# A change to a kernel

A Trainium2 kernel in raw Bass. Each change is traced through the code before it is run; then its result is given, and at the end why.

## The inputs

From the reference program:

~~~python
kernel_name = 'mk_metaformer_d1_conv_nchw256_r4_142b62'
_drawn_inputs = setup_inputs
def setup_inputs(seed: int=0):
    np.random.seed(seed)
    _w = jnp.asarray
    def _rec_inputs():
        import jax
        import jax.numpy as jnp
        _gk = jax.random.key(seed)
        x = -0.0003929 + 0.9999 * jax.random.normal(jax.random.fold_in(_gk, 1), (16, 64, 32, 32), jnp.float32)
        return x
    x = _rec_inputs()
    def _L0_conv_setup():
        import jax, jax.numpy as jnp
        import numpy as np
        from jax import lax
        DN = ('NCHW', 'OHWI', 'NCHW')
        key = jax.random.key(seed)
        k1, k2 = jax.random.split(key)
        N, C_IN, H, W, C_OUT, K = (16, 64, 32, 32, 64, 3)
        x = jax.random.normal(k1, (N, C_IN, H, W), dtype=jnp.float32)
        stdv = 1.0 / np.sqrt(C_IN * K * K)
        weight = jax.random.uniform(k2, (C_OUT, K, K, C_IN), dtype=jnp.float32, minval=-stdv, maxval=stdv)
        return {'x': x, 'weight': weight}
    _L0_conv_all = _L0_conv_setup()
    _L0_conv_in = {k: v for k, v in _L0_conv_all.items() if k in ('weight',)}
    del _L0_conv_all
    def _L0_ffn_setup():
        import math
        import jax, jax.numpy as jnp
        import numpy as np
        CAPACITY_FACTOR = 1.25
        TOP_K = 2
        LN_EPS = 1e-05
        def _layer_norm(x, gamma, beta):
            mu = jnp.mean(x, axis=-1, keepdims=True)
            var = jnp.var(x, axis=-1, keepdims=True)
            return (x - mu) * jax.lax.rsqrt(var + LN_EPS) * gamma + beta
        key = jax.random.key(seed)
        ks = jax.random.split(key, 4)
        B, S, D, F, E = (8, 1024, 64, 128, 8)
        x = jax.random.normal(ks[0], (B, S, D), dtype=jnp.float32)
        Wr = jax.random.normal(ks[1], (D, E), dtype=jnp.float32) / np.sqrt(D)
        br = jnp.zeros((E,), jnp.float32)
        W1 = jax.random.normal(ks[2], (E, D, F), dtype=jnp.float32) / np.sqrt(D)
        b1 = jnp.zeros((E, F), jnp.float32)
        W2 = jax.random.normal(ks[3], (E, F, D), dtype=jnp.float32) / np.sqrt(F)
        b2 = jnp.zeros((E, D), jnp.float32)
        gamma = jnp.ones((D,), jnp.float32)
        beta = jnp.zeros((D,), jnp.float32)
        return {'x': x, 'Wr': Wr, 'br': br, 'W1': W1, 'b1': b1, 'W2': W2, 'b2': b2, 'gamma': gamma, 'beta': beta}
    _L0_ffn_all = _L0_ffn_setup()
    _L0_ffn_in = {k: v for k, v in _L0_ffn_all.items() if k in ('Wr', 'br', 'W1', 'b1', 'W2', 'b2', 'gamma', 'beta')}
    del _L0_ffn_all
    return {'x': x, 'L0_conv_weight': _L0_conv_in['weight'], 'L0_ffn_Wr': _L0_ffn_in['Wr'], 'L0_ffn_br': _L0_ffn_in['br'], 'L0_ffn_W1': _L0_ffn_in['W1'], 'L0_ffn_b1': _L0_ffn_in['b1'], 'L0_ffn_W2': _L0_ffn_in['W2'], 'L0_ffn_b2': _L0_ffn_in['b2'], 'L0_ffn_gamma': _L0_ffn_in['gamma'], 'L0_ffn_beta': _L0_ffn_in['beta']}
def setup_inputs(seed=0):
    import zlib
    import numpy as np
    out = dict(_drawn_inputs(seed))
    spreads = {'L0_ffn_br': (0.0, 0.1),
     'L0_ffn_b1': (0.0, 0.8),
     'L0_ffn_b2': (0.0, 0.8),
     'L0_ffn_gamma': (1.0, 0.6),
     'L0_ffn_beta': (0.0, 0.8)}
    factors = {'L0_ffn_Wr': 8.0}
    for name, (base, spread) in spreads.items():
        noise = np.random.default_rng([zlib.crc32(name.encode()), seed]).standard_normal(out[name].shape)
        drawn = base * np.exp(spread * noise) if base else spread * noise
        out[name] = jnp.asarray(drawn.astype(out[name].dtype))
    for name, factor in factors.items():
        out[name] = (out[name] * factor).astype(out[name].dtype)
    return out
~~~

## The kernel

This version passes the check below. Parts that the changes do not touch are left out, as marked.

~~~python
from contextlib import ExitStack
import numpy as np
import concourse.bass as bass
from concourse import mybir
N_IMG, CH, H, W = 16, 64, 32, 32
TOK = H * W
PAIRS = N_IMG // 2
EXPERTS, FFN = 8, 128
HALF = TOK // 2
ROWS_HALF = H // 2
PW = W + 2
PADDED = (H + 2) * PW
REGIONS = 2 * PADDED
QUARTER = TOK // 4
EPS_LN = 1e-5
CAPACITY = float(-(-N_IMG * TOK * 5 // (4 * EXPERTS)))
RSTD_SCALE = 128.0
W1_SCALE = 64.0
C_CENTER, C_SUM, C_IOTA8, C_PART, C_EYE, C_ONES = 0, 128, 160, 168, 169, 185
C_LOAD = C_ONES + 128
C32 = C_LOAD + 16
C_NEGMEAN, C_SPREAD, C_ID16 = 0, 128, 640
C16 = C_ID16 + 64
WIDE, GROUPS = 2, PAIRS // 2
MAGIC = float(0x5F3759DF)
NEWTON_STEPS = 12
ZERO_OF = [0, 1, 1, 1, 2, 2, 2, 2]
# ... lines 28 to 46 left out
def metaformer(nc, x, conv_w, Wr, br, W1, b1, W2, b2, gamma, beta, const32, const16, out):
    F32, F16, I32, F8 = mybir.dt.float32, mybir.dt.float16, mybir.dt.int32, mybir.dt.float8e4
    ALU, ACT, AX = mybir.AluOpType, mybir.ActivationFunctionType, mybir.AxisListType
    LO, HI = slice(0, 64), slice(64, 128)
    IMG = (LO, HI)
    x_pairs = x.rearrange("(q b) c h w -> q (b c) (h w)", b=2)
    out_pairs = out.rearrange("(q b) c h w -> q (b c) (h w)", b=2)
    with ExitStack() as ctx:
        def sb(name, shape, dt=F32):
            return ctx.enter_context(nc.sbuf_tensor(name, shape, dt))
        def sem(name):
            return ctx.enter_context(nc.semaphore(name))
        xs = sb("xs", [128, PAIRS, TOK])
        us = sb("us", [128, PAIRS, TOK])
        conv16 = sb("conv16", [128, PAIRS, TOK], F16)
        split = sb("split", [128, PAIRS, 2, TOK], F16)
        signs = sb("signs", [128, PAIRS, REGIONS], F8)
# ... lines 64 to 67 left out
        sq = sb("sq", [128, WIDE, TOK])
# ... lines 69 to 72 left out
        rstd_s = sb("rstd_s", [128, 16, 32], F16)
        rstd_t = sb("rstd_t", [128, HALF], F16)
        c32 = sb("c32", [128, C32])
        c16 = sb("c16", [128, C16], F16)
# ... lines 77 to 91 left out
        gam = sb("gam", [128, 1])
        bet = sb("bet", [128, 1])
# ... lines 94 to 109 left out
        b1sel = sb("b1sel", [128, 32])
        b2sel = sb("b2sel", [128, PAIRS])
        ps = ctx.enter_context(nc.psum_tensor("ps", [128, 8, 512], F32))
        cen_ps = [ps[:, b:b + 2, :] for b in (0, 5, 2) + (0,) * (PAIRS - 3)]
        conv_ps = ps[:, 2:4, :]
        var_ps = ps[:, 4, :]
        spread_ps = [ps[:, b:b + 2, :] for b in (5,) * (PAIRS - 1) + (0,)]
        misc_ps = ps[:, 7, :]
        b1_ps = ps[:, 4, 0:32]
        b2_ps = ps[:, 7, 112:112 + PAIRS]
        hid_ps = (ps[:, 0:2, :], ps[:, 2:4, :])
        y_ps = ps[:, 5:7, :]
        spread2_ps = ps[:, 7, :]
        s_x = [sem(f"x_loaded{p}") for p in range(PAIRS)]
        s_c32 = sem("const32_loaded")
        s_c16c = sem("const16_loaded")
        s_cw = sem("conv_weights_loaded")
# ... lines 127 to 129 left out
        s_zero_v = sem("rstd_columns_zeroed")
# ... lines 131 to 136 left out
        s_w1l = sem("w1_low")
        s_w2c = sem("w2_steps")
        s_cen = sem("centred")
        s_sign = sem("signs_done")
        s_keep = sem("centred_kept")
        s_edge = sem("edge_products")
        s_prod0 = sem("first_products_done")
        s_prod = sem("products_done")
        s_stack = [sem(f"stacked{b}") for b in range(3)]
# ... lines 146 to 149 left out
        s_sq = sem("squares_done")
        s_var = sem("variances_done")
# ... lines 152 to 156 left out
        s_rt = sem("rstd_rows")
        s_sp = sem("rstd_spread")
        s_u = sem("tokens_done")
        s_uh = sem("token_high")
# ... lines 161 to 168 left out
        s_res = sem("residual_done")
        s_w2s = sem("w2_selected")
        s_up = sem("up_projected")
        s_gelu = sem("hidden_done")
        s_down = sem("down_projected")
        s_z = sem("mixture_centred")
        s_zr = sem("normalised")
        s_sp2 = sem("rstd_spread2")
        s_o = sem("output_done")
        s_out = sem("output_stored")
        block = ctx.enter_context(nc.Block())
        SIGN_AT = lambda b, p: signs[IMG[b], p, :]
        def padded(ap):
            return ap.rearrange("q (r c) -> q r c", c=PW)
        @block.sync
        def _(sp):
            for p in range(4):
                sp.dma_start(xs[:, p, :], x_pairs[p]).then_inc(s_x[p], 16)
            for b in range(2):
                sp.dma_start(w1f[IMG[b], :, :], W1.rearrange("e d f -> d e f")).then_inc(s_w1, 16)
# ... lines 189 to 201 left out
            def stack_own(p, b, regions):
                at = slice(PADDED * regions[0], PADDED * (regions[-1] + 1))
                sp.dma_start(stack[IMG[b], p % 3, b, at], signs[IMG[b], p, at]).then_inc(s_stack[p % 3], 16)
            def stack_pair(p):
                if p == 0:
                    sp.wait_ge(s_sign, 1)
                    for b in range(2):
                        stack_signs(0, b)
                        stack_own(0, b, (0,))
                    sp.wait_ge(s_prod0, 1)
                    for b in range(2):
                        stack_own(0, b, (1,))
                    return
                sp.wait_ge(s_prod, p)
                if p >= 3:
                    sp.wait_ge(s_conv, 2 * (p - 2))
                for b in range(2):
                    stack_own(p, b, (0, 1))
                    stack_signs(p, b)
            def split_pair(p):
                sp.wait_ge(s_ul, p + 1)
                for b in range(2):
                    sp.dma_start(split[IMG[b], p, b, :], uh[IMG[b], p % 2, :]).then_inc(s_split[p], 16)
                    sp.dma_start(split[IMG[1 - b], p, b, :], ul[IMG[b], p % 2, :]).then_inc(s_split[p], 16)
            for s in range(PAIRS + 5):
                if s < PAIRS:
                    stack_pair(s)
                    if s + 4 < PAIRS:
                        sp.dma_start(xs[:, s + 4, :], x_pairs[s + 4]).then_inc(s_x[s + 4], 16)
                if s >= 5:
                    split_pair(s - 5)
            for p in range(PAIRS):
                sp.wait_ge(s_o, p + 1)
                sp.dma_start(out_pairs[p], xs[:, p, :]).then_inc(s_out, 16)
            sp.wait_ge(s_out, 16 * PAIRS)
        @block.tensor
        def _(pe):
            def centre(p, h):
                if h == 0:
                    pe.wait_ge(s_x[p], 16)
                if p == 0:
                    pe.wait_ge(s_c32, 16)
                elif p >= 3 and h == 0:
                    pe.wait_ge(s_keep, p if p > 3 else 1)
                nc.tensor.matmul(cen_ps[p][:, h, :], c32[:, C_CENTER:C_CENTER + 128],
                                 xs[:, p, h * HALF:(h + 1) * HALF], start=True, stop=True).then_inc(s_cen, 1)
            def turn_conv_weights():
                pe.wait_ge(s_cw_ord, 6)
                pe.wait_ge(s_c16c, 16)
                tr = misc_ps[:, 0:384].bitcast(F16).rearrange("q (n o) -> q n o", o=64)
                n = 0
                for b in range(2):
                    for r in range(3):
                        for h in range(2):
                            mm = nc.tensor.transpose(tr[:, n, :], cwo[:, b, r, h, :, :].rearrange("o t i -> o (t i)"),
                                                     c16[0:64, C_ID16:C_ID16 + 64])
                            n += 1
                mm.then_inc(s_cw_tr, 1)
            def convolve(p):
                pe.wait_ge(s_stack[p % 3], 64 * (p // 3 + 1) + (32 if p % 3 == 0 else 0))
                if p == 0:
                    pe.wait_ge(s_cw_done, 1)
                    pe.wait_ge(s_keep, 3)
                for h in range(2):
                    if p >= 1:
                        pe.wait_ge(s_xc, 2 * (p - 1) + h + 1)
                    for r in range(3):
                        for t in range(2):
                            for b in range(2):
                                rows = padded(stack[:, p % 3, b, t * PADDED:(t + 1) * PADDED])
                                at = ROWS_HALF * h + r
                                mm = nc.tensor.matmul(conv_ps[IMG[b], h, :], cwT[:, b, r, t, :],
                                                      rows[:, at:at + ROWS_HALF, t:t + W],
                                                      start=(r == 0 and t == 0), stop=(r == 2 and t == 1),
                                                      skip_group_check=True)
                    mm.then_inc(s_conv, 1)
# ... lines 278 to 282 left out
                                          skip_group_check=True)
                    mm.then_inc(s_cc, 1)
            def variances(g):
                pairs = WIDE if g < GROUPS else 1
                pe.wait_ge(s_sq, WIDE * min(g + 1, GROUPS) + max(g + 1 - GROUPS, 0))
                if g >= 1:
                    pe.wait_ge(s_vt, g)
                run = pairs * QUARTER
                flat = sq[:].rearrange("q s n -> q (s n)")
                for j in range(4):
                    mm = nc.tensor.matmul(var_ps[32 * j:32 * j + 32, 0:run], c32[:, C_SUM:C_SUM + 32],
                                          flat[:, j * run:(j + 1) * run], start=True, stop=True)
                mm.then_inc(s_var, 1)
            def spread(p):
                if p % WIDE == 0:
                    pe.wait_ge(s_rt, p // WIDE + 1)
                if 1 <= p < PAIRS - 1:
                    pe.wait_ge(s_u, p)
                for h in range(2):
                    j = 2 * (p % WIDE) + h
                    mm = nc.tensor.matmul(spread_ps[p][:, h, :], c16[:, C_SPREAD + 128 * j:C_SPREAD + 128 * (j + 1)],
                                          rstd_t[:], start=True, stop=True)
                mm.then_inc(s_sp, 1)
            for p in range(3):
                centre(p, 0)
                centre(p, 1)
                if p == 0:
                    turn_conv_weights()
            for p in range(PAIRS):
                convolve(p)
                if p + 3 < PAIRS:
                    centre(p + 3, 0)
                centre_conv(p)
                if p + 3 < PAIRS:
                    centre(p + 3, 1)
                if p >= 3:
                    spread(p - 3)
                if p >= WIDE and p % WIDE == 0:
                    variances(p // WIDE - 1)
            spread(PAIRS - 3)
            variances(GROUPS - 1)
            spread(PAIRS - 2)
            spread(PAIRS - 1)
            pe.wait_ge(s_ublk, 3)
            nc.tensor.matmul(misc_ps[0:N_IMG, 0:8], ublk[:].rearrange("q b n -> q (b n)"), wr[:],
# ... lines 328 to 343 left out
            def up(p, k, b):
                u = 2 * (2 * p + k) + b
                e = pe.value_load(offs[0:1, 0, k * 16 + b * PAIRS + p:k * 16 + b * PAIRS + p + 1],
                                  min_val=0, max_val=(EXPERTS - 1) * 2 * FFN)
                if k == 0:
                    pe.wait_ge(s_split[p], 64)
                if u >= 2:
                    pe.wait_ge(s_gelu, u - 1)
                table = w1s[:].rearrange("q e s f -> q (e s f)")
                for h in range(2):
                    for part in range(2):
                        mm = nc.tensor.matmul(hid_ps[b][:, h, :], table[:, bass.ds(e + part * FFN, FFN)],
                                              split[:, p, b, h * HALF:(h + 1) * HALF],
                                              start=(part == 0), stop=(part == 1))
                mm.then_inc(s_up, 1)
            def down(p, k):
                pe.wait_ge(s_gelu, 2 * (2 * p + k) + 2)
                pe.wait_ge(s_w2s, 4 * p + 2 * k + 2)
                if k == 0 and p >= 1:
                    pe.wait_ge(s_z, p)
                for h in range(2):
                    for b in range(2):
                        mm = nc.tensor.matmul(y_ps[IMG[b], h, :], w2sel[:, k, b, p, :],
                                              hid[:, k, b, h * HALF:(h + 1) * HALF],
                                              start=(k == 0), stop=(k == 1), skip_group_check=True)
                mm.then_inc(s_down, 1)
            def spread_out(p, h):
                if h == 0:
                    pe.wait_ge(s_rt, GROUPS + p + 1)
                if p == 0 and h == 0:
                    pe.wait_ge(s_route["biases"], 2)
                if p + h >= 1:
                    pe.wait_ge(s_zr, 2 * p + h)
                for j in range(2):
                    q = 2 * h + j
                    mm = nc.tensor.matmul(spread2_ps[:, j * QUARTER:(j + 1) * QUARTER],
                                          c16[:, C_SPREAD + 128 * q:C_SPREAD + 128 * (q + 1)], rstd_t[:, 0:QUARTER],
                                          start=True, stop=True)
                mm.then_inc(s_sp2, 1)
            pe.wait_ge(s_w1l, 1)
            pe.wait_ge(s_route["offsets"], 1)
            chosen_b1()
            for p in range(PAIRS):
                up(p, 0, 0)
                up(p, 0, 1)
                if p == 0:
# ... lines 390 to 395 left out
                up(p, 1, 1)
                if p >= 2:
                    spread_out(p - 2, 1)
                down(p, 0)
                if p >= 1:
                    variances(GROUPS + p - 1)
            down(PAIRS - 1, 1)
            spread_out(PAIRS - 2, 0)
            spread_out(PAIRS - 2, 1)
            variances(GROUPS + PAIRS - 1)
            spread_out(PAIRS - 1, 0)
            spread_out(PAIRS - 1, 1)
        @block.scalar
        def _(act):
            act.dma_start(c32[:], const32).then_inc(s_c32, 16)
            act.dma_start(cw[:], conv_w).then_inc(s_cw, 16)
            act.dma_start(c16[:], const16).then_inc(s_c16c, 16)
            act.wait_ge(s_cw, 16)
            nc.scalar.activation(cws[:], cw[:], ACT.Sign).then_inc(s_cw_sign, 1)
            def signs_of(p):
                act.wait_ge(s_cen, 2 * p + 2)
                act.wait_ge(s_zero, 1 + ZERO_OF[p])
                grid = padded(signs[:, p, 0:PADDED])[:, 1:1 + H, 1:1 + W]
                nc.scalar.activation(grid, cen_ps[p].rearrange("q h (r c) -> q (h r) c", c=W), ACT.Sign,
                                     saturate=False).then_inc(s_sign, 1)
                nc.scalar.activation(us[:, p, :], cen_ps[p].rearrange("q h n -> q (h n)"), ACT.Copy).then_inc(s_keep, 1)
            def keep_conv(p):
                for h in range(2):
                    act.wait_ge(s_conv, 2 * p + h + 1)
                    nc.scalar.activation(conv16[:, p, h * HALF:(h + 1) * HALF], conv_ps[:, h, :],
                                         ACT.Copy).then_inc(s_c16, 1)
            def square(n):
                if n < PAIRS:
                    act.wait_ge(s_xc, 2 * n + 2)
                else:
                    act.wait_ge(s_z, n - PAIRS + 1)
                slot = n % WIDE if n < PAIRS else 0
                if n >= PAIRS:
                    act.wait_ge(s_var, GROUPS + n - PAIRS)
                elif n >= WIDE:
                    act.wait_ge(s_var, n // WIDE)
                nc.scalar.activation(sq[:, slot, :], us[:, n % PAIRS, :], ACT.Square).then_inc(s_sq, 1)
            def token_high(p):
                act.wait_ge(s_u, p + 1)
                if p >= 2:
                    act.wait_ge(s_split[p - 2], 64)
                nc.scalar.activation(uh[:, p % 2, :], us[:, p, :], ACT.Copy).then_inc(s_uh, 1)
# ... lines 443 to 446 left out
            for p in range(PAIRS):
                if p >= 1:
                    square(p - 1)
                keep_conv(p)
                if p + 3 < PAIRS:
                    signs_of(p + 3)
                if p >= 3:
                    token_high(p - 3)
            square(PAIRS - 1)
            for p in range(PAIRS - 3, PAIRS):
                token_high(p)
            for n, (source, result) in enumerate(((logit[:, 0, :], expo[:, 0, :]), (logit[:, 1, :], expo[:, 1, :]),
                                                  (top8[:, 0:2], top_exp[:]))):
# ... lines 460 to 467 left out
            def gelu(p, k, b):
                u = 2 * (2 * p + k) + b
                act.wait_ge(s_up, u + 1)
                if u == 0:
                    act.wait_ge(s_route["biases"], 1)
                if p >= 1:
                    act.wait_ge(s_down, 2 * p + k - 1)
                col = k * 16 + b * PAIRS + p
                nc.scalar.activation(hid[:, k, b, :], hid_ps[b].rearrange("q h n -> q (h n)"), ACT.Gelu,
                                     bias=b1sel[:, col:col + 1], scale=1 / W1_SCALE).then_inc(s_gelu, 1)
# ... lines 478 to 481 left out
                if p >= 1:
                    square(PAIRS + p - 1)
                gelu(p, 1, 1)
            square(2 * PAIRS - 1)
        @block.gpsimd
        def _(pool):
            words = signs[:].rearrange("q p n -> q (p n)").bitcast(F32)
# ... lines 489 to 525 left out
                    select_w2(p + 1)
                nc.gpsimd.tensor_tensor(out=xs[:, p, :], in0=xs[:, p, :], in1=conv16[:, p, :],
                                        op=ALU.add).then_inc(s_res, 1)
        @block.vector
        def _(dve):
            nc.vector.memset(rstd_s[:], 0.0).then_inc(s_zero_v, 1)
            nc.vector.memset(ublk[:], 0.0).then_inc(s_ublk, 1)
            def edges(p):
                dve.wait_ge(s_sign, p + 1)
                if p == 1:
                    dve.wait_ge(s_prod0, 1)
                elif p >= 2:
                    dve.wait_ge(s_prod, p - 1)
                nc.vector.tensor_tensor(out=edge[:, 1:PADDED - 1], in0=signs[:, p, 0:PADDED - 2],
                                        in1=signs[:, p, 2:PADDED], op=ALU.mult).then_inc(s_edge, 1)
# ... lines 541 to 566 left out
                nc.vector.scalar_tensor_tensor(out=b2f[:], in0=b2m[:].broadcast_to([EXPERTS, CH]), scalar=-1.0 / CH,
                                               in1=b2f[:], op0=ALU.mult, op1=ALU.add).then_inc(s_w2c, 1)
            def inverse_deviations(g):
                pairs = WIDE if g < GROUPS else 1
                run, blocks = pairs * QUARTER, pairs * 8
                v, y, a, b = (stat[:, i, 0:blocks, :] for i in range(4))
                dve.wait_ge(s_var, g + 1)
                nc.vector.transpose(var_t[:, 0:run], var_ps[:, 0:run]).then_inc(s_vt, 1)
                dve.wait_ge(s_vt, g + 1)
                last = [NEWTON_STEPS * g]
                def step(i):
                    last[0] += 1
                    i.then_inc(s_newton, 1)
                    dve.wait_ge(s_newton, last[0])
                V = nc.vector
                step(V.tensor_scalar(v, var_t[:, 0:run].rearrange("q (a c) -> q a c", c=32)[:, :, 0:2],
                                     RSTD_SCALE ** -2, EPS_LN * RSTD_SCALE ** -2, ALU.mult, ALU.add))
                step(V.tensor_scalar(y.bitcast(I32), v.bitcast(I32), -0.5, MAGIC, ALU.mult, ALU.add))
                step(V.tensor_tensor(out=a, in0=y, in1=y, op=ALU.mult))
                step(V.tensor_tensor(out=a, in0=a, in1=v, op=ALU.mult))
                step(V.tensor_scalar(b, a, 0.375, -1.25, ALU.mult, ALU.add))
                step(V.tensor_tensor(out=b, in0=b, in1=a, op=ALU.mult))
                step(V.scalar_tensor_tensor(out=y, in0=b, scalar=1.875, in1=y, op0=ALU.add, op1=ALU.mult))
                step(V.tensor_tensor(out=a, in0=y, in1=y, op=ALU.mult))
                step(V.scalar_tensor_tensor(out=a, in0=a, scalar=-0.5, in1=v, op0=ALU.mult, op1=ALU.mult))
                step(V.scalar_tensor_tensor(out=y, in0=a, scalar=1.5, in1=y, op0=ALU.add, op1=ALU.mult))
                if g == 0:
                    dve.wait_ge(s_zero_v, 1)
                step(V.tensor_copy(rstd_s[:, 0:blocks, 0:2], y))
                step(V.tensor_tensor(out=rstd_s[:, 0:blocks, 2:4], in0=y, in1=rstd_s[:, 0:blocks, 0:2],
                                     op=ALU.subtract))
                assert last[0] == NEWTON_STEPS * (g + 1)
                if 1 <= g <= GROUPS:
                    dve.wait_ge(s_sp, WIDE * g)
                elif g > GROUPS:
                    dve.wait_ge(s_sp2, 2 * (g - GROUPS))
                nc.vector.transpose(rstd_t[:, 0:run], rstd_s[:, 0:blocks, :].rearrange("q a c -> q (a c)")).then_inc(s_rt, 1)
            def residual(p):
                for h in range(2):
                    half = us[:, p, h * HALF:(h + 1) * HALF]
                    dve.wait_ge(s_cc, 2 * p + h + 1)
                    nc.vector.tensor_tensor(out=half, in0=half, in1=conv_ps[:, h, :], op=ALU.add).then_inc(s_xc, 1)
            def tokens(p):
                dve.wait_ge(s_sp, p + 1)
                nc.vector.scalar_tensor_tensor(out=us[:, p, :], in0=us[:, p, :], scalar=1.0,
                                               in1=spread_ps[p].rearrange("q h n -> q (h n)"), op0=ALU.mult, op1=ALU.mult,
                                               accum_out=usum[:, p:p + 1]).then_inc(s_u, 1)
# ... lines 614 to 621 left out
            for p in range(1, 3):
                edges(p)
            expert_weights()
            for p in range(PAIRS):
                residual(p)
                if p >= 3:
                    tokens(p - 3)
                if p >= WIDE and p % WIDE == 0:
                    inverse_deviations(p // WIDE - 1)
                if p + 3 < PAIRS:
                    edges(p + 3)
            tokens(PAIRS - 3)
            inverse_deviations(GROUPS - 1)
            tokens(PAIRS - 2)
            tokens(PAIRS - 1)
            dve.wait_ge(s_u, PAIRS)
            dve.wait_ge(s_ublk, 1)
            nc.vector.tensor_copy(ublk[LO, 0, :], usum[LO, :]).then_inc(s_ublk, 1)
            nc.vector.tensor_copy(ublk[HI, 1, :], usum[HI, :]).then_inc(s_ublk, 1)
            V = nc.vector
            def then(name, i, value=1):
                i.then_inc(s_route[name], 1)
                dve.wait_ge(s_route[name], value)
# ... lines 645 to 684 left out
            then("dense", V.tensor_tensor(out=wden[:, 0, :], in0=wden[:, 0, :], in1=wden[:, 1, :], op=ALU.add), 2)
            dve.wait_ge(s_route_pe, 5)
            then("biases", V.tensor_copy(b2sel[:], b2_ps), 2)
            def mixture(p):
                dve.wait_ge(s_down, 2 * p + 2)
                nc.vector.scalar_tensor_tensor(out=us[:, p, :], in0=y_ps.rearrange("q h n -> q (h n)"),
                                               scalar=b2sel[:, p:p + 1], in1=us[:, p, :],
                                               op0=ALU.add, op1=ALU.add).then_inc(s_z, 1)
            def normalise(p, h):
                dve.wait_ge(s_sp2, 2 * p + h + 1)
                half = us[:, p, h * HALF:(h + 1) * HALF]
                nc.vector.scalar_tensor_tensor(out=half, in0=half, scalar=gam[:], in1=spread2_ps,
                                               op0=ALU.mult, op1=ALU.mult).then_inc(s_zr, 1)
            def output(p):
                dve.wait_ge(s_zr, 2 * p + 2)
                dve.wait_ge(s_res, p + 1)
                nc.vector.scalar_tensor_tensor(out=xs[:, p, :], in0=us[:, p, :], scalar=bet[:], in1=xs[:, p, :],
                                               op0=ALU.add, op1=ALU.add).then_inc(s_o, 1)
            for p in range(PAIRS):
                if p >= 1:
                    mixture(p - 1)
                if p >= 2:
                    normalise(p - 2, 0)
                    normalise(p - 2, 1)
                    output(p - 2)
                if p >= 1:
                    inverse_deviations(GROUPS + p - 1)
            mixture(PAIRS - 1)
            normalise(PAIRS - 2, 0)
            normalise(PAIRS - 2, 1)
            inverse_deviations(GROUPS + PAIRS - 1)
            output(PAIRS - 2)
            normalise(PAIRS - 1, 0)
            normalise(PAIRS - 1, 1)
            output(PAIRS - 1)
_INS = ["x", "L0_conv_weight", "L0_ffn_Wr", "L0_ffn_br", "L0_ffn_W1", "L0_ffn_b1", "L0_ffn_W2", "L0_ffn_b2",
        "L0_ffn_gamma", "L0_ffn_beta"]
def kernel(**inputs):
# ... lines 723 to 727 left out
    c32, c16 = constants()
    for name, a in [(n, np.ascontiguousarray(inputs[n])) for n in _INS] + [("const32", c32), ("const16", c16)]:
        arrays[f"in_{name}"] = a
        args.append(nc.dram_tensor(f"in_{name}", a.shape, _mybir.dt.from_np(a.dtype), kind="ExternalInput").ap())
    args.append(nc.dram_tensor("out_0", (N_IMG, CH, H, W), _mybir.dt.float32, kind="ExternalOutput").ap())
# ... lines 733 to 735 left out
~~~

## The check

Each version is built for the chip and then run in the instruction-level simulator with its race detector on. The run must end, and the outputs must be finite and agree with the reference within bounds. A version can fail by a data race, a semaphore race, a deadlock, NaN or inf, wrong values, a read of memory that it has not written, or a refusal by the build. The simulator fills memory that was never written with NaN and refuses most reads of bytes that still belong to an earlier tile. The race detector takes semaphore waits and drains, with what follows from them, as order. Queue order serves between TensorE's matmuls and transposes, except in the row-tile case below; on another engine it does not order a compute instruction's write after an earlier compute instruction's read, whatever the distance. It also counts as data races, when nothing orders them, two engines on one PSUM bank and 32-partition quadrant, reads included; two matmuls from different row tiles of one tiling mode into one bank and quadrant; and two Pool instructions in which different Q7 cores both read or both write the same 16 partitions, the cores being counted from each operand's start partition. A wait on an engine's compute instruction covers its earlier compute instructions. Most reads of SBUF or PSUM bytes last written under another tensor's name are refused, padding included.

## Change 1, to the kernel above

~~~diff
--- before.py
+++ after.py
@@ -21,7 +21,12 @@
 C32 = C_LOAD + 16
 C_NEGMEAN, C_SPREAD, C_ID16 = 0, 128, 640
 C16 = C_ID16 + 64
-WIDE, GROUPS = 2, PAIRS // 2
+GROUP = [(0,), (1, 2), (3, 4), (5, 6), (7,)]
+GROUPS = len(GROUP)
+WIDE = 2
+GROUP += [(PAIRS + p,) for p in range(PAIRS)]
+GROUP_OF = {n: g for g, members in enumerate(GROUP) for n in members}
+WARM_UP = 7
 MAGIC = float(0x5F3759DF)
 NEWTON_STEPS = 12
 ZERO_OF = [0, 1, 1, 1, 2, 2, 2, 2]
@@ -110,16 +115,17 @@
         b1sel = sb("b1sel", [128, 32])
         b2sel = sb("b2sel", [128, PAIRS])
         ps = ctx.enter_context(nc.psum_tensor("ps", [128, 8, 512], F32))
-        cen_ps = [ps[:, b:b + 2, :] for b in (0, 5, 2) + (0,) * (PAIRS - 3)]
+        cen_ps = [ps[:, b:b + 2, :] for b in (0, 5, 0, 5) + (0,) * (PAIRS - 4)]
         conv_ps = ps[:, 2:4, :]
         var_ps = ps[:, 4, :]
-        spread_ps = [ps[:, b:b + 2, :] for b in (5,) * (PAIRS - 1) + (0,)]
+        spread_ps = [ps[:, b:b + 2, :] for b in (5,) * (PAIRS - 3) + (0, 5, 0)]
         misc_ps = ps[:, 7, :]
         b1_ps = ps[:, 4, 0:32]
         b2_ps = ps[:, 7, 112:112 + PAIRS]
         hid_ps = (ps[:, 0:2, :], ps[:, 2:4, :])
         y_ps = ps[:, 5:7, :]
         spread2_ps = ps[:, 7, :]
+        s_x0 = [sem(f"x_half_loaded{h}") for h in range(2)]
         s_x = [sem(f"x_loaded{p}") for p in range(PAIRS)]
         s_c32 = sem("const32_loaded")
         s_c16c = sem("const16_loaded")
@@ -137,6 +143,7 @@
         s_w1l = sem("w1_low")
         s_w2c = sem("w2_steps")
         s_cen = sem("centred")
+        s_sign0 = sem("first_signs_done")
         s_sign = sem("signs_done")
         s_keep = sem("centred_kept")
         s_edge = sem("edge_products")
@@ -175,14 +182,18 @@
         s_zr = sem("normalised")
         s_sp2 = sem("rstd_spread2")
         s_o = sem("output_done")
+        s_beta = sem("beta_added")
+        s_o_pool = sem("output_done_by_pool")
         s_out = sem("output_stored")
         block = ctx.enter_context(nc.Block())
-        SIGN_AT = lambda b, p: signs[IMG[b], p, :]
         def padded(ap):
             return ap.rearrange("q (r c) -> q r c", c=PW)
         @block.sync
         def _(sp):
-            for p in range(4):
+            for h in range(2):
+                at = slice(h * HALF, (h + 1) * HALF)
+                sp.dma_start(xs[:, 0, at], x_pairs[0][:, at]).then_inc(s_x0[h], 16)
+            for p in range(1, 4):
                 sp.dma_start(xs[:, p, :], x_pairs[p]).then_inc(s_x[p], 16)
             for b in range(2):
                 sp.dma_start(w1f[IMG[b], :, :], W1.rearrange("e d f -> d e f")).then_inc(s_w1, 16)
@@ -204,7 +215,7 @@
                 sp.dma_start(stack[IMG[b], p % 3, b, at], signs[IMG[b], p, at]).then_inc(s_stack[p % 3], 16)
             def stack_pair(p):
                 if p == 0:
-                    sp.wait_ge(s_sign, 1)
+                    sp.wait_ge(s_sign0, 2)
                     for b in range(2):
                         stack_signs(0, b)
                         stack_own(0, b, (0,))
@@ -223,26 +234,35 @@
                 for b in range(2):
                     sp.dma_start(split[IMG[b], p, b, :], uh[IMG[b], p % 2, :]).then_inc(s_split[p], 16)
                     sp.dma_start(split[IMG[1 - b], p, b, :], ul[IMG[b], p % 2, :]).then_inc(s_split[p], 16)
-            for s in range(PAIRS + 5):
+            for s in range(PAIRS + 6):
                 if s < PAIRS:
                     stack_pair(s)
                     if s + 4 < PAIRS:
                         sp.dma_start(xs[:, s + 4, :], x_pairs[s + 4]).then_inc(s_x[s + 4], 16)
-                if s >= 5:
-                    split_pair(s - 5)
-            for p in range(PAIRS):
-                sp.wait_ge(s_o, p + 1)
+                if s >= 6:
+                    split_pair(s - 6)
+            for p in range(PAIRS - 1):
+                if p < PAIRS - 3:
+                    sp.wait_ge(s_o, p + 1)
+                else:
+                    sp.wait_ge(s_o_pool, p - (PAIRS - 3) + 1)
                 sp.dma_start(out_pairs[p], xs[:, p, :]).then_inc(s_out, 16)
-            sp.wait_ge(s_out, 16 * PAIRS)
+            for h in range(2):
+                at = slice(h * HALF, (h + 1) * HALF)
+                sp.wait_ge(s_o, PAIRS - 3 + h + 1)
+                sp.dma_start(out_pairs[PAIRS - 1][:, at], xs[:, PAIRS - 1, at]).then_inc(s_out, 16)
+            sp.wait_ge(s_out, 16 * (PAIRS + 1))
         @block.tensor
         def _(pe):
             def centre(p, h):
-                if h == 0:
+                if p == 0:
+                    pe.wait_ge(s_x0[h], 16)
+                elif h == 0:
                     pe.wait_ge(s_x[p], 16)
-                if p == 0:
+                if p == 0 and h == 0:
                     pe.wait_ge(s_c32, 16)
-                elif p >= 3 and h == 0:
-                    pe.wait_ge(s_keep, p if p > 3 else 1)
+                if p >= 2 and h == 0:
+                    pe.wait_ge(s_keep, p - 1 if p < 5 else p)
                 nc.tensor.matmul(cen_ps[p][:, h, :], c32[:, C_CENTER:C_CENTER + 128],
                                  xs[:, p, h * HALF:(h + 1) * HALF], start=True, stop=True).then_inc(s_cen, 1)
             def turn_conv_weights():
@@ -257,12 +277,12 @@
                                                      c16[0:64, C_ID16:C_ID16 + 64])
                             n += 1
                 mm.then_inc(s_cw_tr, 1)
-            def convolve(p):
-                pe.wait_ge(s_stack[p % 3], 64 * (p // 3 + 1) + (32 if p % 3 == 0 else 0))
+            def convolve(p, halves=(0, 1)):
+                if 0 in halves:
+                    pe.wait_ge(s_stack[p % 3], 64 * (p // 3 + 1) + (32 if p % 3 == 0 else 0))
                 if p == 0:
                     pe.wait_ge(s_cw_done, 1)
-                    pe.wait_ge(s_keep, 3)
-                for h in range(2):
+                for h in halves:
                     if p >= 1:
                         pe.wait_ge(s_xc, 2 * (p - 1) + h + 1)
                     for r in range(3):
@@ -283,32 +303,56 @@
                                           skip_group_check=True)
                     mm.then_inc(s_cc, 1)
             def variances(g):
-                pairs = WIDE if g < GROUPS else 1
-                pe.wait_ge(s_sq, WIDE * min(g + 1, GROUPS) + max(g + 1 - GROUPS, 0))
+                pairs, slot = len(GROUP[g]), GROUP[g][0] % WIDE if len(GROUP[g]) == 1 else 0
+                pe.wait_ge(s_sq, GROUP[g][-1] + 1 + (g == len(GROUP) - 1))
                 if g >= 1:
                     pe.wait_ge(s_vt, g)
                 run = pairs * QUARTER
-                flat = sq[:].rearrange("q s n -> q (s n)")
                 for j in range(4):
+                    if pairs == 1:
+                        runs = sq[:, slot, j * run:(j + 1) * run]
+                    else:
+                        runs = sq[:, 1 - j // 2, (j % 2) * run:(j % 2 + 1) * run]
                     mm = nc.tensor.matmul(var_ps[32 * j:32 * j + 32, 0:run], c32[:, C_SUM:C_SUM + 32],
-                                          flat[:, j * run:(j + 1) * run], start=True, stop=True)
+                                          runs, start=True, stop=True)
                 mm.then_inc(s_var, 1)
             def spread(p):
-                if p % WIDE == 0:
-                    pe.wait_ge(s_rt, p // WIDE + 1)
-                if 1 <= p < PAIRS - 1:
+                g = GROUP_OF[p]
+                if p == GROUP[g][0]:
+                    pe.wait_ge(s_rt, g + 1)
+                if p == 0:
+                    pe.wait_ge(s_keep, 4)
+                elif p < PAIRS - 3:
                     pe.wait_ge(s_u, p)
+                elif p == PAIRS - 3:
+                    pe.wait_ge(s_keep, PAIRS)
+                else:
+                    pe.wait_ge(s_u, p - 1)
                 for h in range(2):
-                    j = 2 * (p % WIDE) + h
-                    mm = nc.tensor.matmul(spread_ps[p][:, h, :], c16[:, C_SPREAD + 128 * j:C_SPREAD + 128 * (j + 1)],
-                                          rstd_t[:], start=True, stop=True)
+                    if len(GROUP[g]) == 1:
+                        for j in range(2):
+                            q = 2 * h + j
+                            mm = nc.tensor.matmul(spread_ps[p][:, h, j * QUARTER:(j + 1) * QUARTER],
+                                                  c16[:, C_SPREAD + 128 * q:C_SPREAD + 128 * (q + 1)],
+                                                  rstd_t[:, 0:QUARTER], start=True, stop=True)
+                    else:
+                        q = 2 * (p - GROUP[g][0]) + h
+                        mm = nc.tensor.matmul(spread_ps[p][:, h, :],
+                                              c16[:, C_SPREAD + 128 * q:C_SPREAD + 128 * (q + 1)],
+                                              rstd_t[:], start=True, stop=True)
                 mm.then_inc(s_sp, 1)
-            for p in range(3):
+            pe.wait_ge(s_zero_v, 1)
+            blank = rstd_s[:].rearrange("q a c -> q (a c)")
+            for i in range(WARM_UP):
+                nc.tensor.matmul(var_ps, blank[:, 0:128], blank, start=True, stop=True)
+            for p in range(2):
                 centre(p, 0)
                 centre(p, 1)
                 if p == 0:
                     turn_conv_weights()
-            for p in range(PAIRS):
+            centre(2, 0)
+            centre(2, 1)
+            for p in range(PAIRS - 1):
                 convolve(p)
                 if p + 3 < PAIRS:
                     centre(p + 3, 0)
@@ -317,11 +361,16 @@
                     centre(p + 3, 1)
                 if p >= 3:
                     spread(p - 3)
-                if p >= WIDE and p % WIDE == 0:
-                    variances(p // WIDE - 1)
+                if p >= 1 and p == GROUP[GROUP_OF[p - 1]][-1] + 1:
+                    variances(GROUP_OF[p - 1])
+            spread(PAIRS - 4)
+            convolve(PAIRS - 1, (0,))
+            variances(GROUPS - 2)
+            convolve(PAIRS - 1, (1,))
+            centre_conv(PAIRS - 1)
             spread(PAIRS - 3)
+            spread(PAIRS - 2)
             variances(GROUPS - 1)
-            spread(PAIRS - 2)
             spread(PAIRS - 1)
             pe.wait_ge(s_ublk, 3)
             nc.tensor.matmul(misc_ps[0:N_IMG, 0:8], ublk[:].rearrange("q b n -> q (b n)"), wr[:],
@@ -356,33 +405,36 @@
                                               split[:, p, b, h * HALF:(h + 1) * HALF],
                                               start=(part == 0), stop=(part == 1))
                 mm.then_inc(s_up, 1)
-            def down(p, k):
-                pe.wait_ge(s_gelu, 2 * (2 * p + k) + 2)
-                pe.wait_ge(s_w2s, 4 * p + 2 * k + 2)
-                if k == 0 and p >= 1:
-                    pe.wait_ge(s_z, p)
-                for h in range(2):
+            def down(p, k, halves=(0, 1)):
+                if 0 in halves:
+                    pe.wait_ge(s_gelu, 2 * (2 * p + k) + 2)
+                    pe.wait_ge(s_w2s, 4 * p + 2 * k + 2)
+                    if k == 0 and p >= 1:
+                        pe.wait_ge(s_z, p)
+                for h in halves:
                     for b in range(2):
                         mm = nc.tensor.matmul(y_ps[IMG[b], h, :], w2sel[:, k, b, p, :],
                                               hid[:, k, b, h * HALF:(h + 1) * HALF],
                                               start=(k == 0), stop=(k == 1), skip_group_check=True)
-                mm.then_inc(s_down, 1)
+                    mm.then_inc(s_down, 1)
             def spread_out(p, h):
                 if h == 0:
                     pe.wait_ge(s_rt, GROUPS + p + 1)
                 if p == 0 and h == 0:
                     pe.wait_ge(s_route["biases"], 2)
-                if p + h >= 1:
+                if 1 <= p + h and p < PAIRS - 1:
                     pe.wait_ge(s_zr, 2 * p + h)
+                to = spread2_ps if p < PAIRS - 1 else ps[:, h, :]
                 for j in range(2):
                     q = 2 * h + j
-                    mm = nc.tensor.matmul(spread2_ps[:, j * QUARTER:(j + 1) * QUARTER],
+                    mm = nc.tensor.matmul(to[:, j * QUARTER:(j + 1) * QUARTER],
                                           c16[:, C_SPREAD + 128 * q:C_SPREAD + 128 * (q + 1)], rstd_t[:, 0:QUARTER],
                                           start=True, stop=True)
                 mm.then_inc(s_sp2, 1)
             pe.wait_ge(s_w1l, 1)
             pe.wait_ge(s_route["offsets"], 1)
             chosen_b1()
+            last = PAIRS - 1
             for p in range(PAIRS):
                 up(p, 0, 0)
                 up(p, 0, 1)
@@ -396,15 +448,19 @@
                 up(p, 1, 1)
                 if p >= 2:
                     spread_out(p - 2, 1)
-                down(p, 0)
-                if p >= 1:
+                if p < last:
+                    down(p, 0)
+                if 1 <= p < last:
                     variances(GROUPS + p - 1)
-            down(PAIRS - 1, 1)
-            spread_out(PAIRS - 2, 0)
-            spread_out(PAIRS - 2, 1)
-            variances(GROUPS + PAIRS - 1)
-            spread_out(PAIRS - 1, 0)
-            spread_out(PAIRS - 1, 1)
+            down(last, 0, (0,))
+            variances(GROUPS + last - 1)
+            down(last, 0, (1,))
+            down(last, 1)
+            for p in range(last - 1, last + 1):
+                if p == last:
+                    variances(GROUPS + p)
+                for h in range(2):
+                    spread_out(p, h)
         @block.scalar
         def _(act):
             act.dma_start(c32[:], const32).then_inc(s_c32, 16)
@@ -413,28 +469,33 @@
             act.wait_ge(s_cw, 16)
             nc.scalar.activation(cws[:], cw[:], ACT.Sign).then_inc(s_cw_sign, 1)
             def signs_of(p):
-                act.wait_ge(s_cen, 2 * p + 2)
                 act.wait_ge(s_zero, 1 + ZERO_OF[p])
                 grid = padded(signs[:, p, 0:PADDED])[:, 1:1 + H, 1:1 + W]
-                nc.scalar.activation(grid, cen_ps[p].rearrange("q h (r c) -> q (h r) c", c=W), ACT.Sign,
-                                     saturate=False).then_inc(s_sign, 1)
+                if p == 0:
+                    for h in range(2):
+                        act.wait_ge(s_cen, h + 1)
+                        nc.scalar.activation(grid[:, h * ROWS_HALF:(h + 1) * ROWS_HALF, :],
+                                             cen_ps[p][:, h, :].rearrange("q (r c) -> q r c", c=W), ACT.Sign,
+                                             saturate=False).then_inc(s_sign0, 1)
+                else:
+                    act.wait_ge(s_cen, 2 * p + 2)
+                    nc.scalar.activation(grid, cen_ps[p].rearrange("q h (r c) -> q (h r) c", c=W), ACT.Sign,
+                                         saturate=False).then_inc(s_sign, 1)
                 nc.scalar.activation(us[:, p, :], cen_ps[p].rearrange("q h n -> q (h n)"), ACT.Copy).then_inc(s_keep, 1)
             def keep_conv(p):
                 for h in range(2):
                     act.wait_ge(s_conv, 2 * p + h + 1)
                     nc.scalar.activation(conv16[:, p, h * HALF:(h + 1) * HALF], conv_ps[:, h, :],
                                          ACT.Copy).then_inc(s_c16, 1)
-            def square(n):
+            def square(n, h=None):
                 if n < PAIRS:
                     act.wait_ge(s_xc, 2 * n + 2)
                 else:
-                    act.wait_ge(s_z, n - PAIRS + 1)
-                slot = n % WIDE if n < PAIRS else 0
-                if n >= PAIRS:
-                    act.wait_ge(s_var, GROUPS + n - PAIRS)
-                elif n >= WIDE:
-                    act.wait_ge(s_var, n // WIDE)
-                nc.scalar.activation(sq[:, slot, :], us[:, n % PAIRS, :], ACT.Square).then_inc(s_sq, 1)
+                    act.wait_ge(s_z, n - PAIRS + (h or 0) + 1)
+                if n >= WIDE and not h:
+                    act.wait_ge(s_var, GROUP_OF[n - WIDE] + 1)
+                at = slice(0, TOK) if h is None else slice(h * HALF, (h + 1) * HALF)
+                nc.scalar.activation(sq[:, n % WIDE, at], us[:, n % PAIRS, at], ACT.Square).then_inc(s_sq, 1)
             def token_high(p):
                 act.wait_ge(s_u, p + 1)
                 if p >= 2:
@@ -450,9 +511,10 @@
                 keep_conv(p)
                 if p + 3 < PAIRS:
                     signs_of(p + 3)
-                if p >= 3:
+                if p >= 3 and p < PAIRS - 1:
                     token_high(p - 3)
             square(PAIRS - 1)
+            token_high(PAIRS - 4)
             for p in range(PAIRS - 3, PAIRS):
                 token_high(p)
             for n, (source, result) in enumerate(((logit[:, 0, :], expo[:, 0, :]), (logit[:, 1, :], expo[:, 1, :]),
@@ -471,7 +533,7 @@
                 if u == 0:
                     act.wait_ge(s_route["biases"], 1)
                 if p >= 1:
-                    act.wait_ge(s_down, 2 * p + k - 1)
+                    act.wait_ge(s_down, 4 * (p - 1) + 2 * k + 2)
                 col = k * 16 + b * PAIRS + p
                 nc.scalar.activation(hid[:, k, b, :], hid_ps[b].rearrange("q h n -> q (h n)"), ACT.Gelu,
                                      bias=b1sel[:, col:col + 1], scale=1 / W1_SCALE).then_inc(s_gelu, 1)
@@ -482,7 +544,12 @@
                 if p >= 1:
                     square(PAIRS + p - 1)
                 gelu(p, 1, 1)
-            square(2 * PAIRS - 1)
+            for p in (PAIRS - 3, PAIRS - 2):
+                if p == PAIRS - 2:
+                    for h in range(2):
+                        square(2 * PAIRS - 1, h)
+                act.wait_ge(s_zr, 2 * p + 2)
+                nc.scalar.activation(us[:, p, :], us[:, p, :], ACT.Identity, bias=bet[:]).then_inc(s_beta, 1)
         @block.gpsimd
         def _(pool):
             words = signs[:].rearrange("q p n -> q (p n)").bitcast(F32)
@@ -526,12 +593,20 @@
                     select_w2(p + 1)
                 nc.gpsimd.tensor_tensor(out=xs[:, p, :], in0=xs[:, p, :], in1=conv16[:, p, :],
                                         op=ALU.add).then_inc(s_res, 1)
+            for n, p in enumerate((PAIRS - 3, PAIRS - 2)):
+                pool.wait_ge(s_beta, n + 1)
+                pool.wait_ge(s_res, p + 1)
+                nc.gpsimd.tensor_tensor(out=xs[:, p, :], in0=us[:, p, :], in1=xs[:, p, :],
+                                        op=ALU.add).then_inc(s_o_pool, 1)
         @block.vector
         def _(dve):
             nc.vector.memset(rstd_s[:], 0.0).then_inc(s_zero_v, 1)
             nc.vector.memset(ublk[:], 0.0).then_inc(s_ublk, 1)
             def edges(p):
-                dve.wait_ge(s_sign, p + 1)
+                if p == 0:
+                    dve.wait_ge(s_sign0, 2)
+                else:
+                    dve.wait_ge(s_sign, p)
                 if p == 1:
                     dve.wait_ge(s_prod0, 1)
                 elif p >= 2:
@@ -567,7 +642,7 @@
                 nc.vector.scalar_tensor_tensor(out=b2f[:], in0=b2m[:].broadcast_to([EXPERTS, CH]), scalar=-1.0 / CH,
                                                in1=b2f[:], op0=ALU.mult, op1=ALU.add).then_inc(s_w2c, 1)
             def inverse_deviations(g):
-                pairs = WIDE if g < GROUPS else 1
+                pairs = len(GROUP[g])
                 run, blocks = pairs * QUARTER, pairs * 8
                 v, y, a, b = (stat[:, i, 0:blocks, :] for i in range(4))
                 dve.wait_ge(s_var, g + 1)
@@ -597,7 +672,7 @@
                                      op=ALU.subtract))
                 assert last[0] == NEWTON_STEPS * (g + 1)
                 if 1 <= g <= GROUPS:
-                    dve.wait_ge(s_sp, WIDE * g)
+                    dve.wait_ge(s_sp, GROUP[g - 1][-1] + 1)
                 elif g > GROUPS:
                     dve.wait_ge(s_sp2, 2 * (g - GROUPS))
                 nc.vector.transpose(rstd_t[:, 0:run], rstd_s[:, 0:blocks, :].rearrange("q a c -> q (a c)")).then_inc(s_rt, 1)
@@ -622,17 +697,20 @@
             for p in range(1, 3):
                 edges(p)
             expert_weights()
-            for p in range(PAIRS):
+            for p in range(PAIRS - 1):
                 residual(p)
                 if p >= 3:
                     tokens(p - 3)
-                if p >= WIDE and p % WIDE == 0:
-                    inverse_deviations(p // WIDE - 1)
+                if p >= 1 and p == GROUP[GROUP_OF[p - 1]][-1] + 1:
+                    inverse_deviations(GROUP_OF[p - 1])
                 if p + 3 < PAIRS:
                     edges(p + 3)
+            tokens(PAIRS - 4)
+            inverse_deviations(GROUPS - 2)
+            residual(PAIRS - 1)
             tokens(PAIRS - 3)
+            tokens(PAIRS - 2)
             inverse_deviations(GROUPS - 1)
-            tokens(PAIRS - 2)
             tokens(PAIRS - 1)
             dve.wait_ge(s_u, PAIRS)
             dve.wait_ge(s_ublk, 1)
@@ -685,38 +763,43 @@
             then("dense", V.tensor_tensor(out=wden[:, 0, :], in0=wden[:, 0, :], in1=wden[:, 1, :], op=ALU.add), 2)
             dve.wait_ge(s_route_pe, 5)
             then("biases", V.tensor_copy(b2sel[:], b2_ps), 2)
-            def mixture(p):
-                dve.wait_ge(s_down, 2 * p + 2)
-                nc.vector.scalar_tensor_tensor(out=us[:, p, :], in0=y_ps.rearrange("q h n -> q (h n)"),
-                                               scalar=b2sel[:, p:p + 1], in1=us[:, p, :],
+            def mixture(p, h=None):
+                at = slice(0, TOK) if h is None else slice(h * HALF, (h + 1) * HALF)
+                dve.wait_ge(s_down, 4 * p + 4 - (h == 0))
+                nc.vector.scalar_tensor_tensor(out=us[:, p, at], in0=y_ps.rearrange("q h n -> q (h n)")[:, at],
+                                               scalar=b2sel[:, p:p + 1], in1=us[:, p, at],
                                                op0=ALU.add, op1=ALU.add).then_inc(s_z, 1)
             def normalise(p, h):
                 dve.wait_ge(s_sp2, 2 * p + h + 1)
                 half = us[:, p, h * HALF:(h + 1) * HALF]
-                nc.vector.scalar_tensor_tensor(out=half, in0=half, scalar=gam[:], in1=spread2_ps,
+                spread = spread2_ps if p < PAIRS - 1 else ps[:, h, :]
+                nc.vector.scalar_tensor_tensor(out=half, in0=half, scalar=gam[:], in1=spread,
                                                op0=ALU.mult, op1=ALU.mult).then_inc(s_zr, 1)
-            def output(p):
-                dve.wait_ge(s_zr, 2 * p + 2)
+            def output(p, h=None):
+                at = slice(0, TOK) if h is None else slice(h * HALF, (h + 1) * HALF)
+                dve.wait_ge(s_zr, 2 * p + 2 - (h == 0))
                 dve.wait_ge(s_res, p + 1)
-                nc.vector.scalar_tensor_tensor(out=xs[:, p, :], in0=us[:, p, :], scalar=bet[:], in1=xs[:, p, :],
+                nc.vector.scalar_tensor_tensor(out=xs[:, p, at], in0=us[:, p, at], scalar=bet[:], in1=xs[:, p, at],
                                                op0=ALU.add, op1=ALU.add).then_inc(s_o, 1)
+            last = PAIRS - 1
             for p in range(PAIRS):
                 if p >= 1:
                     mixture(p - 1)
                 if p >= 2:
                     normalise(p - 2, 0)
                     normalise(p - 2, 1)
-                    output(p - 2)
+                    if p < last:
+                        output(p - 2)
                 if p >= 1:
                     inverse_deviations(GROUPS + p - 1)
-            mixture(PAIRS - 1)
-            normalise(PAIRS - 2, 0)
-            normalise(PAIRS - 2, 1)
-            inverse_deviations(GROUPS + PAIRS - 1)
-            output(PAIRS - 2)
-            normalise(PAIRS - 1, 0)
-            normalise(PAIRS - 1, 1)
-            output(PAIRS - 1)
+            for h in range(2):
+                mixture(last, h)
+            for h in range(2):
+                normalise(last - 1, h)
+            inverse_deviations(GROUPS + last)
+            for h in range(2):
+                normalise(last, h)
+                output(last, h)
 _INS = ["x", "L0_conv_weight", "L0_ffn_Wr", "L0_ffn_br", "L0_ffn_W1", "L0_ffn_b1", "L0_ffn_W2", "L0_ffn_b2",
         "L0_ffn_gamma", "L0_ffn_beta"]
 def kernel(**inputs):
~~~

### Trace

1. The diff in order.
- Constants: `GROUP` becomes (0),(1,2),(3,4),(5,6),(7), then (8)…(15). `GROUPS`=5, `WIDE`=2, `WARM_UP`=7.
- PSUM: `cen_ps` banks by pair 0,5,0,5,0,0,0,0; `spread_ps` banks 5,5,5,5,5,0,5,0.
- New semaphores `s_x0[2]`, `s_sign0`, `s_beta`, `s_o_pool`; `SIGN_AT` removed.
- Sync: pair 0 loaded in halves, `split_pair` one trip later, output stores by `s_o` or `s_o_pool`, pair 7 stored in halves.
- PE: `centre` waits, `convolve` halves without the keep wait, `variances` and `spread` by group, warm-up matmuls in bank 4, new tail order, `down` counts halves, last `spread_out` in banks 0 and 1.
- ACT: split first signs, `square` slots by parity, moved `token_high(4)`, new `s_down` counts, bias add for pairs 5 and 6.
- Pool: final adds for pairs 5 and 6. DVE: matching `edges`, group, tail, `mixture` and `output` changes.

2. Banks of `centre`. `pe.wait_ge(s_keep, p - 1 if p < 5 else p)` gives pair 2 ≥1 (bank 0 held pair 0), pair 3 ≥2 (bank 5 held pair 1), pair 4 ≥3 (bank 0 held pair 2), and pairs 5, 6, 7 ≥5, 6, 7. The keep of each pair follows its Sign read on ACT, so the wait covers both. `convolve(0)` lost keep ≥3, which guarded pair 2 in bank 2. Pair 2 now lies in bank 0, so banks 2 and 3 have no earlier printed reader.

3. Does anything order `residual(0)`, which writes `us[:, 0, :]`, after the ACT Copy now? It waits `s_cc`. `centre_conv` is partly left out. Its input `conv16` comes from `keep_conv(0)`, queued on ACT after the copies of the first pairs, so waiting for that result carries the order. The left-out lines are not altered.

4. Pair 0 halves. Each `s_x0[h]` gets 16 from one DMA and `centre(0, h)` waits 16. `signs_of(0)` half h waits `s_cen` h+1 and reads only bank h, while PE may write bank 1. The Copy after both halves sits behind `s_cen` ≥2. `s_sign0` reaches 2; both `stack_pair(0)` and `edges(0)` wait 2. `s_sign` then counts pairs from 1, and `dve.wait_ge(s_sign, p)` matches. `product` and `stack_signs` are left out; no printed line waits the old count.

5. Warm-up. `blank` is `rstd_s` as [128,512] fp16, zeroed by the memset behind `s_zero_v` ≥1. Output is 512 fp32 columns, exactly bank 4. Could the first `tensor_copy(rstd_s...)` overtake these reads? It follows `s_var` ≥1, raised by later PE matmuls, which complete in program order per the Trainium skill's TensorE page ("TensorE: Matmul & The Clock Gate"). `variances(0)` overwrites bank 4 with start=True; closed.

6. Data layout of groups. Pair 1 goes to `sq` slot 1 and pair 2 to slot 0. With run=512, j=0,1 read slot `1 - j // 2`=1, halves 0 and 1; j=2,3 read slot 0. `spread` uses q=2(p−first)+h, so partition block j and q agree. For a single pair run=256, j is the quarter, and q=2h+j writes columns j·256 of half h. Pair 7 uses slot 1, pair 8 slot 0, pair 15 slot 1. The second start in a bank clears bits, not data (Trainium skill, PSUM page), so the neighbouring quarter survives.

7. Reuse of `sq`. `square(n)` waits `s_var` ≥ `GROUP_OF[n-2]+1`: n=2→1, 3→2, 4→2, 5→3, 6→3, 7→4, 8→4, 9→5, 10→6, 15→11. Each is the variance that read the same slot. `s_sq` wants 1,3,5,7,8, then 9…15 for groups 5…11, and 17 for group 12. Pair 15 gives two increments, 15+2=17.

8. First phase for deadlock. `variances(0)` runs on PE trip 1 and `square(0)` on ACT trip 1. On trip 3 `spread(0)` waits `s_rt` 1 and keep 4, then `variances(1)` wants squares 0–2, the last at the start of ACT trip 3. DVE trip 3 runs `tokens(0)`, then `inverse_deviations(1)` with `s_sp` ≥1. Trip 5 gives `spread(2)`, `variances(2)`, then `s_sp` ≥3 on DVE. In the tail `spread(4)` needs `s_u` 4 from DVE trip 6; `convolve(7,(0,))` needs `s_xc` 13; `variances(3)` needs square 6. DVE does `tokens(4)`, inverse 3 (`s_sp` ≥5), `residual(7)`. `spread(5)` needs rt 4 and keep 8, `spread(6)` needs u 5, `variances(4)` needs square 7. Inverse 4 needs `s_sp` 7, and `spread(7)` needs rt 5 and u 6. No cycle.

9. Spread banks. `spread(0)` in bank 5 follows pair 3's keep. `spread(5)` in bank 0 follows keep 8. `spread(6)` in bank 5 follows `tokens(4)`; `spread(7)` in bank 0 follows `tokens(5)`. `rstd_t` is rewritten only after `s_sp` 1, 3, 5, 7, 8, covering all readers of the previous group.

10. Does the later `split_pair` block ACT? `token_high(2)` on ACT trip 5 needs split 0, now after `stack_pair(6)`. That needs `s_prod` 6 and `s_conv` 8; signs 6 are made on ACT trip 3, edges 6 on DVE trip 3, conv 3 on PE trip 3. `token_high(3)` needs `stack_pair(7)`, fed by signs 7 of ACT trip 4 and `s_conv` 10. `token_low` and `product` order is left out, so that part stays unproven; the printed lines show no loop. `token_high(4)` waits split 2, which stands behind no stack beyond `stack_pair(7)`.

11. `s_down`. `down(p,k)` ends at 4p+2k+2. `gelu` waits 4(p−1)+2k+2, the last reader of `hid[:, k]`. `mixture(p)` waits 4p+4; for pair 7 the halves wait 31 and 32. At 31 DVE reads bank 5 while PE writes bank 6. `s_z` becomes 8 and 9, exactly what the two halves of `square(15)` wait for.

12. PE/ACT/DVE tail. ACT first waits `s_zr` 12, supplied by `normalise(5)` in DVE trip 7, whose `spread_out(5,1)` is before `down(7,0)`. Then `square(15)` halves follow `mixture(7)` halves. `variances(12)` comes after `spread_out(6,1)`, which needs `s_zr` 13, and DVE reaches `normalise(6)` before inverse 12. `spread_out(7)` writes banks 0 and 1 without a `s_zr` wait; `down(7,1)` already waited `s_gelu` 32, so `hid_ps[0]` is read out. `normalise(7,0)` reads bank 0 while PE writes bank 1. `normalise(7)` cannot overtake `square(15)`: sq, var, rt and sp2 chain them.

13. New reader of `bet` on ACT: who waits for its DMA? ACT waits `s_zr` 12 from DVE, after DVE's `output(0)` has used `bet`. DVE's load wait, wherever placed, precedes that use and is carried over. ACT writes `us[:, 6, :]` after `s_zr` 14, beyond its own `square(14)` read through the variance chain. Pool waits `s_beta` and `s_res` p+1, uses SBUF only and the same partitions; fp32 adds are legal there.

14. Stores. `output` runs for pairs 0–4, then two halves: `s_o` 5, 6, 7. Sync waits 1–5, Pool 1–2, then `PAIRS - 3 + h + 1` = 6, 7. Nine DMAs give 144 = 16·9.

15. No fault is found. The riskiest new access is the last `spread_out` into banks 0 and 1 without its own bank wait, closed by `pe.wait_ge(s_gelu, 2 * (2 * p + k) + 2)` in `down(last, 1)`. Residual risk lies in left-out Pool order around `token_low` with the delayed split. The forecast is a pass.

Verdict before the run: it passes the check (chance of passing: 84 in 100).

### Result

The version passed the check.

## Why change 1 passed

A near version failed with a semaphore race:

~~~text
SemaphoreRace: PE (I-191) waits for semaphore $100 x_loaded0 >= 16, which can be met by SP (I-52) (incremented it to 16) and also by SP (I-53) (incremented it to 32): on hardware the wait may pass after either.
~~~

From that version to this one:

~~~diff
--- before.py
+++ after.py
@@ -126,4 +126,5 @@
         y_ps = ps[:, 5:7, :]
         spread2_ps = ps[:, 7, :]
+        s_x0 = [sem(f"x_half_loaded{h}") for h in range(2)]
         s_x = [sem(f"x_loaded{p}") for p in range(PAIRS)]
         s_c32 = sem("const32_loaded")
@@ -192,5 +193,5 @@
             for h in range(2):
                 at = slice(h * HALF, (h + 1) * HALF)
-                sp.dma_start(xs[:, 0, at], x_pairs[0][:, at]).then_inc(s_x[0], 16)
+                sp.dma_start(xs[:, 0, at], x_pairs[0][:, at]).then_inc(s_x0[h], 16)
             for p in range(1, 4):
                 sp.dma_start(xs[:, p, :], x_pairs[p]).then_inc(s_x[p], 16)
@@ -256,5 +257,5 @@
             def centre(p, h):
                 if p == 0:
-                    pe.wait_ge(s_x[0], 16 * (h + 1))
+                    pe.wait_ge(s_x0[h], 16)
                 elif h == 0:
                     pe.wait_ge(s_x[p], 16)
~~~

The easiest place to break was the halved load of pair 0. `centre(0, 0)` reads columns 0 to 511 of `xs` and must start only when that half has landed.

In the near version both DMAs did `.then_inc(s_x[0], 16)`, and PE waited `pe.wait_ge(s_x[0], 16 * (h + 1))`. The message says that the wait for `x_loaded0 >= 16` on PE (I-191) can be met by SP (I-52), which incremented it to 16, and also by SP (I-53), which incremented it to 32. The two DMAs are likely the halves h=0 and h=1.

This version gives each half its own count: `.then_inc(s_x0[h], 16)` and `pe.wait_ge(s_x0[h], 16)`. Each semaphore gets one increment of 16, so a single DMA can meet each wait.

The deciding rule, that of two DMAs' increments on one semaphore the one which a `wait_ge` did not count must be ordered after the wait or after the increment that it counted, lies behind the message; the check's text only names a semaphore race as a failure. The Trainium skill's DMA page ("DMA: Bandwidth & Descriptors") agrees for the chip. A DMA's 16 counts come from up to 16 engines that finish independently, so the early counts of a second DMA on a shared semaphore can fill the wait before the first has landed. What the near version does on a chip was not run.

The trace in hindsight. The forecast was right. Step 4 decided the contested place: "Each `s_x0[h]` gets 16 from one DMA and `centre(0, h)` waits 16", which the code confirms, though it did not set down why a shared count would fail.

Step 3 rested on `centre_conv`, step 4 in part on `product` and `stack_signs`, step 10 on `token_low` and `product`, and step 13 on a `bet` load wait that is not printed. The pass settles these doubts for the simulator only, including the delayed split of step 10.

To carry over. When one DMA load is split into halves that are waited for separately, check that each half increments a semaphore of its own, or that the second half's increment is ordered after the first half's or after the wait for it; with both halves on one counter and neither order, a wait for 16 can be met by either.
